# A change to a kernel

A Trainium2 kernel in Tile for eight cores. Each change is traced through the code before it is run; then its result is given, and at the end why.

## The inputs

From the reference program:

~~~python
kernel_name = 'mk_adj_resnorm_d4_adj_r2_62e921'
~~~

The reference program's inputs, by name, type and shape, before any split over the cores:

~~~text
x: bfloat16 [64, 128, 128]
adj: bfloat16 [64, 128, 128]
L0_gnn_Wq: bfloat16 [128, 128]
L0_gnn_Wk: bfloat16 [128, 128]
L0_gnn_Wv: bfloat16 [128, 128]
L1_gnn_W_l: bfloat16 [128, 128]
L1_gnn_W_r: bfloat16 [128, 128]
L1_gnn_w_attn: bfloat16 [16]
L2_gnn_W1: bfloat16 [256, 128]
L2_gnn_b1: bfloat16 [128]
L2_gnn_W2: bfloat16 [128, 128]
L2_gnn_b2: bfloat16 [128]
L2_gnn_gamma: bfloat16 [128]
L2_gnn_beta: bfloat16 [128]
L3_gnn_weight: bfloat16 [128, 128]
L3_gnn_bias: bfloat16 [128]
~~~

## The kernel

This version passes the check below.

~~~python
from contextlib import ExitStack
import concourse.bass as bass
from concourse import mybir
from concourse.libnrt import PhysicalAddress, get_dma_mask_from_physical, logical_to_physical_core_id
FP32 = mybir.dt.float32
BF16 = mybir.dt.bfloat16
FP16 = mybir.dt.float16
AF = mybir.ActivationFunctionType
ALU = mybir.AluOpType
AX = mybir.AxisListType
G = 8
P = 128
NCH = 10
E = NCH * P
PIECES = [(0, 512), (512, 512), (1024, 256)]
BIG = -1.0e30
EPS = 1e-5
SLOPE = 0.2
def input_shard_spec():
    ax = ("core_a", "core_b", "hbm")
    return {"x": (ax, None, None), "adj": (ax, None, None)}
def kernel(tc, ins, outs):
    nc = tc.nc
    out = outs[0]
    nc.scalar.preload_act_table_set("natural_log_exp_and_others")
    with (
        tc.sbuf_pool(name="const", bufs=1) as cp,
        tc.sbuf_pool(name="keep", bufs=1) as kp,
        tc.psum_pool(name="psum", bufs=1) as psum,
    ):
      x4 = kp.tile([P, G, P], BF16, name="x4")
      with ExitStack() as work:
        wp, bp, w3, w4 = [work.enter_context(tc.sbuf_pool(name=n, bufs=b)) for n, b in (("work", 2), ("big", 1), ("w3", 3), ("w4", 4))]
        X = kp.tile([P, G, P], BF16, name="X")
        A = kp.tile([P, G, P], BF16, name="A")
        adj = ins["adj"].rearrange("g i j -> i g j")
        xin = ins["x"].rearrange("g n h -> n g h")
        def load(name, shape, src, eng):
            t = cp.tile(shape, BF16, name=name)
            eng.dma_start(out=t[:], in_=src)
            return t
        nc.sync.dma_start(out=A[:, 0:4, :], in_=adj[:, 0:4, :])
        nc.scalar.dma_start(out=X[:, 0:4, :], in_=xin[:, 0:4, :])
        Wq = load("Wq", [P, P], ins["L0_gnn_Wq"][:, :], nc.sync)
        Wk = load("Wk", [P, P], ins["L0_gnn_Wk"][:, :], nc.scalar)
        Wv = load("Wv", [P, P], ins["L0_gnn_Wv"][:, :], nc.sync)
        nc.sync.dma_start(out=A[:, 4:8, :], in_=adj[:, 4:8, :])
        nc.scalar.dma_start(out=X[:, 4:8, :], in_=xin[:, 4:8, :])
        Wl = load("Wl", [P, P], ins["L1_gnn_W_l"][:, :], nc.sync)
        Wr = load("Wr", [P, P], ins["L1_gnn_W_r"][:, :], nc.sync)
        rows = cp.tile([1, 6, P], BF16, name="rows")
        nc.sync.dma_start(out=rows[:, 5, 0:16], in_=ins["L1_gnn_w_attn"][:].unsqueeze(0))
        W1 = load("W1", [P, 2, P], ins["L2_gnn_W1"].rearrange("(a h) k -> h a k", a=2), nc.sync)
        W2 = load("W2", [P, P], ins["L2_gnn_W2"][:, :], nc.sync)
        for k, nm in enumerate(["L2_gnn_b1", "L2_gnn_b2", "L2_gnn_gamma", "L2_gnn_beta", "L3_gnn_bias"]):
            nc.sync.dma_start(out=rows[:, k, :], in_=ins[nm][:].unsqueeze(0))
        W3 = load("W3", [P, P], ins["L3_gnn_weight"][:, :], nc.sync)
        ones = cp.tile([P, P], BF16, name="ones")
        nc.vector.memset(ones[:], 1.0)
        ident = cp.tile([P, P], BF16, name="ident")
        nc.gpsimd.affine_select(out=ident[:], in_=ones[:], pattern=[[-1, P]], compare_op=ALU.is_equal, fill=0.0, base=0, channel_multiplier=1)
        U = cp.tile([P, P], BF16, name="U")
        nc.gpsimd.affine_select(out=U[:], in_=ones[:], pattern=[[1, P]], compare_op=ALU.is_gt, fill=0.0, base=0, channel_multiplier=-1)
        iota = cp.tile([P, E + 2], FP16, name="iota")
        nc.gpsimd.iota(iota[:], pattern=[[1, E + 2]], base=0, channel_multiplier=0, allow_small_or_imprecise_dtypes=True)
        icol = cp.tile([P, 1], BF16, name="icol")
        nc.gpsimd.iota(icol[:], pattern=[[1, 1]], base=1, channel_multiplier=1, allow_small_or_imprecise_dtypes=True)
        blk = cp.tile([P, 32], BF16, name="blk")
        nc.gpsimd.affine_select(out=blk[:], in_=ones[:, 0:32], pattern=[[-16, 32]], compare_op=ALU.is_ge, fill=0.0, base=0, channel_multiplier=1)
        nc.gpsimd.affine_select(out=blk[:], in_=blk[:], pattern=[[16, 32]], compare_op=ALU.is_ge, fill=0.0, base=15, channel_multiplier=-1)
        epsc = cp.tile([P, 1], FP32, name="epsc")
        nc.vector.memset(epsc[:], EPS)
        one_c = cp.tile([P, 1], FP32, name="one_c")
        nc.vector.memset(one_c[:], 1.0)
        ones16 = cp.tile([P, 1], BF16, name="ones16")
        nc.vector.memset(ones16[:], 1.0)
        C = cp.tile([P, P], BF16, name="C")
        nc.vector.tensor_scalar(out=C[:], in0=ident[:], scalar1=-1.0 / P, scalar2=None, op0=ALU.add)
        icolp = cp.tile([P, 32], BF16, name="icolp")
        icoln = cp.tile([P, 32], BF16, name="icoln")
        def mm(o, l, r, start=True, stop=True, **kw):
            nc.tensor.matmul(o, lhsT=l, rhs=r, start=start, stop=stop, **kw)
        Mqk = cp.tile([P, P], BF16, name="Mqk")
        WvTC = cp.tile([P, P], BF16, name="WvTC")
        WlrT = cp.tile([P, 2, P], BF16, name="WlrT")
        colsf = cp.tile([P, 8], FP32, name="colsf")
        W2c = cp.tile([P, P], BF16, name="W2c")
        W3c = cp.tile([P, P], BF16, name="W3c")
        gC = cp.tile([P, P], BF16, name="gC")
        b2c = cp.tile([P, 1], FP32, name="b2c")
        bg = cp.tile([P, 2], BF16, name="bg")
        cb = cp.tile([P, 2], BF16, name="cb")
        rows2 = cp.tile([2, P], BF16, name="rows2")
        biasC = cp.tile([1, P], BF16, name="biasC")
        b1row = cp.tile([1, 2, P], BF16, name="b1row")
        wblk = cp.tile([P, 32], BF16, name="wblk")
        wblk8 = cp.tile([P, 32], BF16, name="wblk8")
        Wsl = cp.tile([P, 32], BF16, name="Wsl")
        def prep0():
            wps = sm([P, 512])
            mm(wps[:, 0:128], Wq[:], Wk[:])
            nc.scalar.mul(out=Mqk[:], in_=wps[:, 0:128], mul=float(P) ** -0.5)
            mm(wps[:, 128:256], Wv[:], C[:])
            nc.scalar.copy(out=WvTC[:], in_=wps[:, 128:256])
        def prep1():
            wps = sm([P, 512])
            mm(wps[:, 0:128], Wl[:], ident[:])
            mm(wps[:, 128:256], Wr[:], ident[:])
            nc.scalar.copy(out=WlrT[:].rearrange("p a b -> p (a b)"), in_=wps[:, 0:256])
            nc.gpsimd.iota(icolp[:], pattern=[[0, 32]], base=P, channel_multiplier=-1, allow_small_or_imprecise_dtypes=True)
            nc.gpsimd.tensor_scalar(out=icoln[:], in0=icolp[:], scalar1=-1.0, scalar2=None, op0=ALU.mult)
            wex = cp.tile([1, 8, 16], BF16, name="wex")
            nc.gpsimd.tensor_copy(out=wex[:], in_=rows[:, 5, 0:16].unsqueeze(1).to_broadcast([1, 8, 16]))
            mm(wps[:, 256:257], wex[:].rearrange("o h f -> o (h f)"), ones[0:1, 0:1])
            nc.vector.tensor_copy(out=colsf[:, 5:6], in_=wps[:, 256:257])
            nc.vector.tensor_scalar(out=wblk[:], in0=blk[:], scalar1=colsf[:, 5:6], scalar2=None, op0=ALU.mult)
            nc.vector.tensor_scalar(out=wblk8[:], in0=wblk[:], scalar1=1.0 - SLOPE, scalar2=None, op0=ALU.mult)
            mm(wps[:, 288:320], Wl[:], wblk[:])
            nc.vector.tensor_scalar(out=Wsl[:], in0=wps[:, 288:320], scalar1=SLOPE, scalar2=None, op0=ALU.mult)
        def prep2():
            rw = cp.tile([1, 5, P], BF16, name="rw")
            nc.gpsimd.tensor_copy(out=rw[:], in_=rows[:, 0:5, :])
            for src0, dst in ((W2, W2c), (W3, W3c)):
                src = wp.tile([P, P], BF16, name="wsrc")
                nc.gpsimd.tensor_copy(out=src[:], in_=src0[:])
                m = cp.tile([P, 1], FP32, name="wm")
                nc.vector.tensor_reduce(out=m[:], in_=src[:], axis=AX.X, op=ALU.add)
                nc.vector.tensor_scalar(out=m[:], in0=m[:], scalar1=1.0 / P, scalar2=None, op0=ALU.mult)
                nc.vector.tensor_scalar(out=dst[:], in0=src[:], scalar1=m[:], scalar2=None, op0=ALU.subtract)
            rps = sm([P, 512])
            for k in (1, 2, 3):
                mm(rps[:, 300 + k : 301 + k], rw[:, k, :], ones[0:1, 0:1])
            nc.vector.tensor_copy(out=colsf[:, 1:4], in_=rps[:, 301:304])
            nc.vector.tensor_copy(out=cb[:, 0:1], in_=rps[:, 301:302])
            mm(rps[:, 308:309], rw[:, 4, :], ones[0:1, 0:1])
            nc.vector.tensor_copy(out=cb[:, 1:2], in_=rps[:, 308:309])
            nc.vector.tensor_scalar(out=gC[:], in0=C[:], scalar1=colsf[:, 2:3], scalar2=None, op0=ALU.mult)
            mm(rps[:, 310:311], C[:], cb[:, 0:1])
            nc.vector.tensor_copy(out=b2c[:], in_=rps[:, 310:311])
            nc.vector.tensor_copy(out=bg[:, 0:1], in_=colsf[:, 3:4])
            nc.vector.tensor_tensor(out=bg[:, 1:2], in0=b2c[:], in1=colsf[:, 2:3], op=ALU.mult)
            mm(rps[0:2, 0:128], bg[:], C[:])
            nc.vector.tensor_copy(out=rows2[:], in_=rps[0:2, 0:128])
            mm(rps[0:1, 128:256], cb[:, 1:2], C[:])
            nc.vector.tensor_copy(out=biasC[:], in_=rps[0:1, 128:256])
            nc.vector.memset(b1row[:], 0.0)
            nc.vector.tensor_copy(out=b1row[:, 0, :], in_=rw[:, 0, :])
        deg = cp.tile([P, G], FP32, name="deg")
        degb = cp.tile([P, G], BF16, name="degb")
        lo = cp.tile([P, G], FP32, name="lo")
        hi = cp.tile([P, G], FP32, name="hi")
        him1 = cp.tile([P, G], FP32, name="him1")
        half = cp.tile([P, G], FP32, name="half")
        nmid = cp.tile([P, G], FP32, name="nmid")
        dn = cp.tile([P, G], FP32, name="dn")
        R = kp.tile([P, G, P], FP16, name="R")
        x1 = kp.tile([P, G, P], BF16, name="x1")
        x2 = kp.tile([P, G, P], BF16, name="x2")
        x3 = kp.tile([P, G, P], BF16, name="x3")
        AnT = kp.tile([P, G, P], BF16, name="AnT")
        fmine = kp.tile([P, 16], BF16, name="fmine")
        fall = kp.tile([P, 8, 16], BF16, name="fall")
        fint = kp.tile([P, 1], mybir.dt.int32, name="fint")
        SI, SJ, SIT = [None] * G, [None] * G, [None] * G
        class Banks:
            def __init__(self, *ids):
                self.ids, self.k = ids, 0
            def __call__(self, shape=(P, 4, P), dt=FP32):
                i = self.ids[self.k % len(self.ids)]
                self.k += 1
                return psum.tile(list(shape), dt, name=f"bank{i}")
        zx, zy, sm = Banks(0, 1), Banks(2), Banks(3, 4)
        scb = Banks(5, 6, 7)
        def flat(ap):
            return ap.rearrange("p a b -> p (a b)")
        def evac(eng, o, i):
            if eng == "act":
                nc.scalar.copy(out=o, in_=i)
            else:
                nc.vector.tensor_copy(out=o, in_=i)
        def rsqrt_act(t, src, n, bias):
            nc.scalar.activation(out=t, in_=src, func=AF.Ln, bias=bias, scale=1.0 / n)
            nc.scalar.activation(out=t, in_=t, func=AF.Exp, scale=-0.5)
        def ln_graph(y, dst):
            sq = wp.tile([P, P], BF16, name="sq")
            ss = w4.tile([P, 1], FP32, name="ss")
            nc.scalar.activation(out=sq[:], in_=y, func=AF.Square, accum_out=ss[:])
            rsqrt_act(ss[:], ss[:], P, epsc[:])
            nc.vector.tensor_scalar(out=dst, in0=y, scalar1=ss[:], scalar2=None, op0=ALU.mult)
        def transpose4(src, name, m):
            ps = m([P, 4, P], BF16)
            for k in range(4):
                nc.tensor.transpose(ps[:, k, :], src[:, k, :], ident[:])
            t = wp.tile([P, 4, P], BF16, name=name)
            evac("act", t[:], ps[:])
            return t
        def degrees(q):
            s = slice(4 * q, 4 * q + 4)
            nc.vector.tensor_reduce(out=deg[:, s], in_=A[:, s, :], axis=AX.X, op=ALU.add)
            nc.vector.tensor_copy(out=degb[:, s], in_=deg[:, s])
            lops = sm([P, 4])
            mm(lops[:, 0:4], U[:], degb[:, s])
            nc.vector.tensor_copy(out=lo[:, s], in_=lops[:, 0:4])
            nc.vector.tensor_tensor(out=hi[:, s], in0=lo[:, s], in1=deg[:, s], op=ALU.add)
            nc.vector.tensor_scalar(out=him1[:, s], in0=hi[:, s], scalar1=-1.0, scalar2=None, op0=ALU.add)
            if True:
                nc.vector.tensor_scalar(out=half[:, s], in0=deg[:, s], scalar1=0.5, scalar2=None, op0=ALU.mult)
                nc.vector.scalar_tensor_tensor(out=nmid[:, s], in0=lo[:, s], scalar=-1.0, in1=half[:, s], op0=ALU.mult, op1=ALU.subtract)
                nc.vector.tensor_scalar(out=nmid[:, s], in0=nmid[:, s], scalar1=0.5, scalar2=None, op0=ALU.add)
            nc.scalar.activation(out=dn[:, s], in_=deg[:, s], func=AF.Ln, bias=one_c[:], scale=1.0)
            nc.scalar.activation(out=dn[:, s], in_=dn[:, s], func=AF.Exp, scale=-0.5)
        def structure(g, z):
            t = wp.tile([P, E], FP16, name="sit_t")
            si = kp.tile([P, E], BF16, name=f"SI{g}")
            nc.scalar.activation(out=t[:], in_=iota[:, 0:E], func=AF.Abs, bias=nmid[:, g : g + 1])
            nc.vector.tensor_scalar(out=si[:], in0=t[:], scalar1=half[:, g : g + 1], scalar2=None, op0=ALU.is_lt)
            cum = wp.tile([P, P], FP16, name="cum")
            nc.vector.tensor_tensor_scan(out=cum[:], data0=A[:, g, :], data1=A[:, g, :], initial=lo[:, g : g + 1], op0=ALU.add, op1=ALU.bypass)
            nc.vector.tensor_tensor(out=R[:, g, :], in0=cum[:], in1=A[:, g, :], op=ALU.mult)
            ie = (scb if g < 4 else sm)([P, NCH])
            for c in range(NCH):
                mm(ie[:, c : c + 1], si[:, c * P : (c + 1) * P], icol[:])
            ies = kp.tile([P, NCH], FP32, name=f"ies{g}")
            nc.scalar.copy(out=ies[:], in_=ie[:, 0:NCH])
            sit = kp.tile([P, NCH, P], BF16, name=f"SIT{g}")
            for c in range(NCH):
                nc.gpsimd.tensor_scalar(out=sit[:, c, :], in0=iota[:, 1 : P + 1], scalar1=ies[:, c : c + 1], scalar2=None, op0=ALU.is_equal)
            yield
            sj = kp.tile([P, E], BF16, name=f"SJ{g}")
            for (o, w) in PIECES:
                ps = flat(z()[:])
                mm(ps[:, 0:w], R[:, g, :], si[:, o : o + w])
                nc.vector.tensor_tensor(out=sj[:, o : o + w], in0=ps[:, 0:w], in1=iota[:, o + 1 : o + w + 1], op=ALU.is_equal)
                yield
            SI[g], SJ[g], SIT[g] = si, sj, sit
        def layer0(q, z, m):
            g0 = 4 * q
            mbias = wp.tile([P, 4, P], BF16, name="mbias")
            nc.vector.tensor_scalar(out=mbias[:], in0=A[:, g0 : g0 + 4, :], scalar1=0.0, scalar2=BIG, op0=ALU.is_equal, op1=ALU.mult)
            xT = transpose4(X[:, g0 : g0 + 4, :], "xT", m)
            if q == 0:
                prep0()
            yield
            tps = z()
            mm(flat(tps[:]), Mqk[:], flat(xT[:]))
            TT = wp.tile([P, 4, P], BF16, name="TT")
            evac("act", TT[:], tps[:])
            yield
            lps = z()
            for k in range(4):
                mm(lps[:, k, :], TT[:, k, :], xT[:, k, :], True, False)
                mm(lps[:, k, :], ident[:], mbias[:, k, :], False, True)
            nmx = wp.tile([P, 4], FP32, name="nmx")
            nc.vector.tensor_reduce(out=nmx[:], in_=lps[:], axis=AX.X, op=ALU.max, negate=True)
            yield
            pe = wp.tile([P, 4, P], BF16, name="pe")
            sm = wp.tile([P, 4], FP32, name="sm")
            for k in range(4):
                nc.scalar.activation(out=pe[:, k, :], in_=lps[:, k, :], func=AF.Exp, bias=nmx[:, k : k + 1], accum_out=sm[:, k : k + 1])
            nc.vector.reciprocal(out=sm[:], in_=sm[:])
            yield
            pr = wp.tile([P, 4, P], BF16, name="pr")
            for k in range(4):
                nc.vector.scalar_tensor_tensor(out=pr[:, k, :], in0=pe[:, k, :], scalar=sm[:, k : k + 1], in1=A[:, g0 + k, :], op0=ALU.mult, op1=ALU.add)
            yield
            pT = transpose4(pr, "pT", m)
            yield
            px = z()
            for k in range(4):
                mm(px[:, k, :], X[:, g0 + k, :], pT[:, k, :])
            pxT = wp.tile([P, 4, P], BF16, name="pxT")
            evac("act", pxT[:], px[:])
            yield
            y = z()
            for k in range(4):
                mm(y[:, k, :], pxT[:, k, :], WvTC[:], True, False)
                mm(y[:, k, :], xT[:, k, :], C[:], False, True)
            sq = wp.tile([P, P], BF16, name="sq")
            ss = wp.tile([P, 4], FP32, name="ss0")
            for k in range(4):
                nc.scalar.activation(out=sq[:], in_=y[:, k, :], func=AF.Square, accum_out=ss[:, k : k + 1])
            rsqrt_act(ss[:], ss[:], P, epsc[:])
            for k in range(4):
                nc.scalar.activation(out=x1[:, g0 + k, :], in_=y[:, k, :], func=AF.Copy, scale=ss[:, k : k + 1])
            yield
        GLR, PEXP = {}, {}
        def layer1_scores(q, z_, m):
            g0 = 4 * q
            xT = transpose4(x1[:, g0 : g0 + 4, :], "x1T", m)
            yield
            Glr = wp.tile([P, 4, 2, P], BF16, name="Glr")
            for k2 in range(2):
                ps = z_((P, 2, 2, P))
                for k in range(2):
                    mm(flat(ps[:, k]), xT[:, 2 * k2 + k, :], flat(WlrT[:]))
                evac("act", Glr[:, 2 * k2 : 2 * k2 + 2], ps[:])
                yield
            GLR[q] = Glr
            sl_ps = m([P, 4, 32])
            for k in range(4):
                mm(sl_ps[:, k, :], xT[:, k, :], Wsl[:])
            sl = wp.tile([P, 4, 32], BF16, name="sl")
            evac("act", sl[:], sl_ps[:])
            reset = bp.tile([P, E + 1], BF16, name="reset")
            nc.vector.memset(reset[:, 0:1], 0.0)
            nc.vector.memset(reset[:, E : E + 1], 0.0)
            scs = [scb([P, 512]) for i in range(3)]
            for (o, w), ps in zip([(1, 512), (513, 512), (1025, 255)], scs):
                for k in range(4):
                    mm(ps[32 * k : 32 * k + 32, 0:w], icolp[:], SI[g0 + k][:, o : o + w], True, False, tile_position=(0, 32 * k))
                for k in range(4):
                    mm(ps[32 * k : 32 * k + 32, 0:w], icoln[:], SI[g0 + k][:, o - 1 : o + w - 1], False, True, tile_position=(0, 32 * k))
                nc.scalar.mul(out=reset[:, o : o + w], in_=ps[:, 0:w], mul=-BIG)
                yield
            mrun = bp.tile([P, E], FP32, name="mrun")
            def score(p, lz):
                (o, w), sc = PIECES[p], scs[p]
                for k in range(4):
                    mm(sc[32 * k : 32 * k + 32, 0:w], sl[:, k, :], SJ[g0 + k][:, o : o + w], True, False, tile_position=(0, 32 * k))
                for k in range(4):
                    mm(sc[32 * k : 32 * k + 32, 0:w], wblk8[:], lz[:, k, 0:w], False, True, tile_position=(0, 32 * k))
                init = -1.0e30 if o == 0 else mrun[:, o - 1 : o]
                nc.vector.tensor_tensor_scan(out=mrun[:, o : o + w], data0=reset[:, o : o + w], data1=sc[:, 0:w], initial=init, op0=ALU.add, op1=ALU.max)
            pend = None
            for p, (o, w) in enumerate(PIECES):
                lz = wp.tile([P, 4, 512], BF16, name="lz")
                for k in range(4):
                    g = g0 + k
                    z = flat(z_()[:])
                    mm(z[:, 0:w], Glr[:, k, 1, :], SI[g][:, o : o + w], True, False)
                    mm(z[:, 0:w], Glr[:, k, 0, :], SJ[g][:, o : o + w], False, True)
                    nc.scalar.activation(out=lz[:, k, 0:w], in_=z[:, 0:w], func=AF.Relu)
                    if k == 1 and pend:
                        score(*pend)
                    yield
                pend = (p, lz)
            score(*pend)
            yield
            nc.vector.tensor_tensor_scan(out=mrun[:, ::-1], data0=reset[:, E:0:-1], data1=mrun[:, ::-1], initial=-1.0e30, op0=ALU.add, op1=ALU.max)
            yield
            pexp = wp.tile([P, E], BF16, name="pexp")
            for (o, w), sc in zip(PIECES, scs):
                nc.vector.tensor_tensor(out=mrun[:, o : o + w], in0=sc[:, 0:w], in1=mrun[:, o : o + w], op=ALU.subtract)
                nc.scalar.activation(out=pexp[:, o : o + w], in_=mrun[:, o : o + w], func=AF.Exp)
            PEXP[q] = pexp
            yield
        bv, bu, bh, bz, by, bb, ba, bl = [Banks(i) for i in (2, 3, 4, 0, 1, 5, 6, 7)]
        def probs(q):
            pexp = PEXP[q]
            V = wp.tile([P, 4, NCH, 136], BF16, name="V")
            VS[q] = V
            for (c0, n) in [(0, 8), (8, 2)]:
                ps = bv((P, 8, P), BF16)
                for c in range(n):
                    nc.tensor.transpose(ps[:, c, :], pexp[:, (c0 + c) * P : (c0 + c + 1) * P], ident[:])
                nc.vector.tensor_copy(
                    out=V[:, :, c0 : c0 + n, 128:136],
                    in_=ps[:, 0:n, :].rearrange("p c (g h) -> p g c h", g=4)[:, :, :, 0:8],
                )
                yield
        VS = {}
        def stream(q):
            g0 = 4 * q
            Glr, V = GLR[q], VS[q]
            hs, sqs, sitrs, ybs, Hijs = [None] * 4, [None] * 4, [None] * 4, [None] * 4, [None] * 4
            def values(k, p):
                c0, n = [(0, 4), (4, 4), (8, 2)][p]
                ps = bv()
                for c in range(n):
                    mm(ps[:, c, :], SJ[g0 + k][:, (c0 + c) * P : (c0 + c + 1) * P], Glr[:, k, 1, :])
                nc.vector.tensor_tensor(
                    out=V[:, k, c0 : c0 + n, 0:128].rearrange("p c (h f) -> p c h f", h=8),
                    in0=ps[:, 0:n, :].rearrange("p c (h f) -> p c h f", h=8),
                    in1=V[:, k, c0 : c0 + n, 128:136].unsqueeze(3).to_broadcast([P, n, 8, 16]),
                    op=ALU.mult,
                )
            def scatter(k):
                g = g0 + k
                u = bu([P, 136])
                for c in range(NCH):
                    mm(u[:], SIT[g][:, c, :], V[:, k, c, :], c == 0, c == NCH - 1)
                rd = wp.tile([P, 8], FP32, name="rd")
                nc.vector.reciprocal(out=rd[:], in_=u[:, 128:136])
                r = wp.tile([P, P], BF16, name="r")
                nc.vector.tensor_tensor(out=r[:].rearrange("p (h f) -> p h f", h=8), in0=u[:, 0:128].rearrange("p (h f) -> p h f", h=8), in1=rd[:].unsqueeze(2).to_broadcast([P, 8, 16]), op=ALU.mult)
                r2 = wp.tile([P, P], BF16, name="r2")
                nc.vector.scalar_tensor_tensor(out=r2[:], in0=r[:], scalar=SLOPE, in1=r[:], op0=ALU.mult, op1=ALU.max)
                y1 = wp.tile([P, P], FP32, name="y1")
                nm = wp.tile([P, 1], FP32, name="nm")
                nc.vector.scalar_tensor_tensor(out=y1[:], in0=r2[:], scalar=1.0, in1=x1[:, g, :], op0=ALU.mult, op1=ALU.add, accum_out=nm[:])
                nc.vector.tensor_scalar(out=nm[:], in0=nm[:], scalar1=-1.0 / P, scalar2=None, op0=ALU.mult)
                sq = wp.tile([P, P], BF16, name="sq")
                ss = w4.tile([P, 1], FP32, name="ss")
                nc.scalar.activation(out=sq[:], in_=y1[:], func=AF.Square, bias=nm[:], accum_out=ss[:])
                rsqrt_act(ss[:], ss[:], P, epsc[:])
                nc.vector.tensor_scalar(out=x2[:, g, :], in0=y1[:], scalar1=nm[:], scalar2=ss[:], op0=ALU.add, op1=ALU.mult)
            def hij(k):
                ps = bh([P, 2, P])
                mm(ps[:, 0, :], x2[:, g0 + k, :], ident[:])
                xT = wp.tile([P, P], BF16, name="x2T")
                evac("act", xT[:], ps[:, 0, :])
                mm(flat(ps[:]), xT[:], flat(W1[:]), True, False)
                mm(flat(ps[:]), ones[0:1, :], flat(b1row[:]), False, True)
                Hijs[k] = w3.tile([P, 2, P], BF16, name="Hij")
                evac("act", Hijs[k][:], ps[:])
            def za(k, p):
                g = g0 + k
                o, w = PIECES[p]
                if p == 0:
                    hs[k] = w3.tile([P, E], BF16, name="h")
                z = flat(bz()[:])
                mm(z[:, 0:w], Hijs[k][:, 0, :], SI[g][:, o : o + w], True, False)
                mm(z[:, 0:w], Hijs[k][:, 1, :], SJ[g][:, o : o + w], False, True)
                if True:
                    nc.scalar.activation(out=hs[k][:, o : o + w], in_=z[:, 0:w], func=AF.Relu)
            def yt(k, p):
                o, w = PIECES[p]
                if p == 0:
                    sqs[k] = w3.tile([P, E], BF16, name="sqT")
                yT = flat(by()[:])
                mm(yT[:, 0:w], W2c[:], hs[k][:, o : o + w])
                nc.scalar.activation(out=sqs[k][:, o : o + w], in_=yT[:, 0:w], func=AF.Square, bias=b2c[:])
            def rstd(k):
                var = bu([P, NCH])
                for c in range(NCH):
                    mm(var[:, c : c + 1], sqs[k][:, c * P : (c + 1) * P], ones16[:])
                re = wp.tile([P, NCH], FP32, name="re")
                rsqrt_act(re[:], var[:, 0:NCH], P, epsc[:])
                sitrs[k] = w3.tile([P, NCH, P], BF16, name="sitr")
                nc.gpsimd.tensor_tensor(out=sitrs[k][:], in0=SIT[g0 + k][:], in1=re[:].unsqueeze(2).to_broadcast([P, NCH, P]), op=ALU.mult)
            def yb(k, p):
                c0, n = [(0, 4), (4, 4), (8, 2)][p]
                if p == 0:
                    ybs[k] = w3.tile([P, NCH, P], BF16, name="yb")
                ps = bb()
                for c in range(n):
                    mm(ps[:, c, :], hs[k][:, (c0 + c) * P : (c0 + c + 1) * P], W2c[:])
                evac("dve", ybs[k][:, c0 : c0 + n, :], ps[:, 0:n, :])
            def agg(k):
                g = g0 + k
                ag = ba([P, P + 1])
                for c in range(NCH):
                    mm(ag[:, 0:P], ybs[k][:, c, :], sitrs[k][:, c, :], c == 0, c == NCH - 1)
                for c in range(NCH):
                    mm(ag[:, P : P + 1], sitrs[k][:, c, :], ones16[:], c == 0, c == NCH - 1)
                dr = wp.tile([P, 2], BF16, name="dr")
                nc.vector.tensor_copy(out=dr[:, 0:1], in_=deg[:, g : g + 1])
                nc.vector.tensor_copy(out=dr[:, 1:2], in_=ag[:, P : P + 1])
                aggT = wp.tile([P, P], BF16, name="aggT")
                evac("act", aggT[:], ag[:, 0:P])
                mm(ag[0:2, 0:P], dr[:], ident[:])
                drow = wp.tile([2, P], BF16, name="drow")
                nc.vector.tensor_copy(out=drow[:], in_=ag[0:2, 0:P])
                y = bl([P, P])[:]
                mm(y, ident[:], x2[:, g, :], True, False)
                mm(y, aggT[:], gC[:], False, False)
                mm(y, drow[:], rows2[:], False, True)
                ln_graph(y, x3[:, g, :])
            def layer3(k):
                g = g0 + k
                px = ba([P, P])[:]
                mm(px, x3[:, g, :], AnT[:, g, :])
                pxT = wp.tile([P, P], BF16, name="px3T")
                evac("act", pxT[:], px)
                y = bl([P, P])[:]
                mm(y, ident[:], x3[:, g, :], True, False)
                mm(y, ones[0:1, :], biasC[:], False, False)
                mm(y, pxT[:], W3c[:], False, True)
                ln_graph(y, x4[:, g, :])
            return values, scatter, hij, za, yt, rstd, yb, agg, layer3
        def pipeline():
            fs = [stream(0), None]
            def f(i, g, *a):
                fs[g // 4][i](g % 4, *a)
            for step in range(12):
                if step == 3:
                    yield from probs(1)
                    fs[1] = stream(1)
                def on(lag):
                    return 0 <= step - lag < 8
                for p in range(3):
                    if on(0):
                        f(0, step, p)
                    if on(2):
                        f(3, step - 2, p)
                    if on(3):
                        f(4, step - 3, p)
                        f(6, step - 3, p)
                    if p == 0 and on(1):
                        f(1, step - 1)
                    if p == 1 and on(4):
                        f(7, step - 4)
                        f(8, step - 4)
                    yield
                if on(1):
                    f(2, step - 1)
                if on(3):
                    f(5, step - 3)
                yield step
        def norm_adj(q):
            g0 = 4 * q
            B = wp.tile([P, 4, P], BF16, name="Bn")
            nc.gpsimd.tensor_tensor(out=B[:], in0=A[:, g0 : g0 + 4, :], in1=ident[:].unsqueeze(1).to_broadcast([P, 4, P]), op=ALU.add)
            nc.gpsimd.tensor_tensor(out=B[:], in0=B[:], in1=dn[:, g0 : g0 + 4].unsqueeze(2).to_broadcast([P, 4, P]), op=ALU.mult)
            ps = sm([P, 4, P], BF16)
            for k in range(4):
                nc.tensor.transpose(ps[:, k, :], B[:, k, :], ident[:])
            nc.vector.tensor_tensor(out=AnT[:, g0 : g0 + 4, :], in0=ps[:], in1=dn[:, g0 : g0 + 4].unsqueeze(2).to_broadcast([P, 4, P]), op=ALU.mult)
        def chain(*gens):
            for gg in gens:
                yield from gg
        def call(f, *a):
            f(*a)
            yield
        def run(*pairs):
            live = [list(p) for p in pairs]
            while live:
                for p in list(live):
                    for _ in range(p[1]):
                        try:
                            next(p[0])
                        except StopIteration:
                            live.remove(p)
                            break
        def check_edges(cc):
            t = wp.tile([P, G, P], BF16, name="chk")
            nc.gpsimd.tensor_tensor(out=t[:], in0=A[:], in1=A[:], op=ALU.mult)
            nc.gpsimd.tensor_tensor(out=t[:], in0=t[:], in1=A[:], op=ALU.subtract)
            v = wp.tile([P, 1], FP32, name="chkv")
            nc.scalar.activation(out=t[:], in_=t[:], func=AF.Abs, accum_out=v[:])
            vio = wp.tile([P, G + 1], BF16, name="vio")
            nc.vector.tensor_copy(out=vio[:, 0:G], in_=degb[:])
            nc.vector.tensor_copy(out=vio[:, G : G + 1], in_=v[:])
            tot = bu([P, G + 1])
            mm(tot[:], ones[:], vio[:])
            f9 = wp.tile([P, G + 1], FP32, name="f9")
            nc.vector.tensor_scalar(out=f9[:, 0:G], in0=tot[:, 0:G], scalar1=float(E), scalar2=None, op0=ALU.is_gt)
            nc.vector.tensor_scalar(out=f9[:, G : G + 1], in0=tot[:, G : G + 1], scalar1=0.0, scalar2=None, op0=ALU.is_gt)
            nc.vector.memset(fmine[:], 0.0)
            nc.vector.tensor_reduce(out=fmine[:, 0:1], in_=f9[:], axis=AX.X, op=ALU.max)
            inc = cc.remote_dma_broadcast_einops(fall[:], fmine[:], remote_sem=cc.sems[2], repeat="R p f -> S p R f")
            cc.wait_inc(cc.sems[2], inc, acquire=[fall[:]])
            fm = wp.tile([P, 1], FP32, name="fm")
            nc.vector.tensor_reduce(out=fm[:], in_=fall[:, :, 0:1].rearrange("p r f -> p (r f)"), axis=AX.X, op=ALU.max)
            nc.vector.tensor_copy(out=fint[:], in_=fm[:])
        def dense(dp, dq):
            def t_(shape, dt, name):
                return dp.tile(shape, dt, name=name)
            def p_(shape, dt=FP32, name="bank6"):
                return dq.tile(shape, dt, name=name)
            def copy(dst_, src_):
                nc.vector.tensor_copy(out=dst_, in_=src_)
            def transposed(src_, name):
                ps = p_([P, P], BF16, "bank7")
                nc.tensor.transpose(ps[:], src_, ident[:])
                r = t_([P, P], BF16, name)
                copy(r[:], ps[:])
                return r
            def lnorm(y, dst_):
                sq = t_([P, P], BF16, "dsq")
                ss = t_([P, 1], FP32, "dss")
                nc.scalar.activation(out=sq[:], in_=y, func=AF.Square, accum_out=ss[:])
                rsqrt_act(ss[:], ss[:], P, epsc[:])
                nc.vector.tensor_scalar(out=dst_, in0=y, scalar1=ss[:], scalar2=None, op0=ALU.mult)
            bmask = t_([32, P], BF16, "bmask")
            bps = p_([32, P], BF16, "bank7")
            nc.tensor.transpose(bps[:], blk[:], ident[:])
            copy(bmask[:], bps[:])
            b2p = p_([1, P])
            mm(b2p[:], cb[:, 0:1], C[:])
            b2row = t_([1, P], BF16, "b2row")
            copy(b2row[:], b2p[:])
            for g in range(G):
                Ag = A[:, g, :]
                AT = transposed(Ag, "dAT")
                dg = t_([P, 1], FP32, "ddg")
                nc.vector.tensor_reduce(out=dg[:], in_=Ag, axis=AX.X, op=ALU.add)
                mb = t_([P, P], BF16, "dmb")
                nc.vector.tensor_scalar(out=mb[:], in0=Ag, scalar1=0.0, scalar2=BIG, op0=ALU.is_equal, op1=ALU.mult)
                xT = transposed(X[:, g, :], "dxT")
                ps = p_([P, P])
                mm(ps[:], Mqk[:], xT[:])
                TT = t_([P, P], BF16, "dTT")
                copy(TT[:], ps[:])
                lp = p_([P, P])
                mm(lp[:], TT[:], xT[:], True, False)
                mm(lp[:], ident[:], mb[:], False, True)
                nmx = t_([P, 1], FP32, "dnmx")
                nc.vector.tensor_reduce(out=nmx[:], in_=lp[:], axis=AX.X, op=ALU.max, negate=True)
                pe = t_([P, P], BF16, "dpe")
                sm_ = t_([P, 1], FP32, "dsm")
                nc.scalar.activation(out=pe[:], in_=lp[:], func=AF.Exp, bias=nmx[:], accum_out=sm_[:])
                nc.vector.reciprocal(out=sm_[:], in_=sm_[:])
                pr = t_([P, P], BF16, "dpr")
                nc.vector.scalar_tensor_tensor(out=pr[:], in0=pe[:], scalar=sm_[:], in1=Ag, op0=ALU.mult, op1=ALU.add)
                pT = transposed(pr[:], "dpT")
                ps = p_([P, P])
                mm(ps[:], X[:, g, :], pT[:])
                pxT = t_([P, P], BF16, "dpxT")
                copy(pxT[:], ps[:])
                y = p_([P, P])
                mm(y[:], pxT[:], WvTC[:], True, False)
                mm(y[:], xT[:], C[:], False, True)
                X1 = t_([P, P], BF16, "dX1")
                lnorm(y[:], X1[:])
                xT = transposed(X1[:], "dxT")
                GlT = t_([P, P], FP32, "dGlT")
                GrT = t_([P, P], FP32, "dGrT")
                Gr = t_([P, P], BF16, "dGr")
                for dst_, l, r in ((GlT, WlrT[:, 0, :], xT[:]), (GrT, WlrT[:, 1, :], xT[:]), (Gr, xT[:], WlrT[:, 1, :])):
                    ps = p_([P, P])
                    mm(ps[:], l, r)
                    copy(dst_[:], ps[:])
                resT = t_([P, P], BF16, "dresT")
                with tc.For_i(0, P, 1) as i:
                    col = bass.ds(i, 1)
                    zz = t_([P, P], FP32, "dz")
                    nc.vector.tensor_scalar(out=zz[:], in0=GlT[:], scalar1=GrT[:, col], scalar2=None, op0=ALU.add)
                    lz = t_([P, P], BF16, "dlz")
                    nc.vector.scalar_tensor_tensor(out=lz[:], in0=zz[:], scalar=SLOPE, in1=zz[:], op0=ALU.mult, op1=ALU.max)
                    sel = t_([P, 32], BF16, "dsel")
                    copy(sel[:], ident[:, col].to_broadcast([P, 32]))
                    ar = p_([32, P])
                    mm(ar[:], sel[:], Ag)
                    arow = t_([32, P], FP32, "darow")
                    copy(arow[:], ar[:])
                    sc = p_([32, P])
                    mm(sc[:], wblk[:], lz[:])
                    em = t_([32, P], FP32, "dem")
                    nc.vector.tensor_tensor(out=em[:], in0=sc[:], in1=arow[:], op=ALU.mult)
                    nc.vector.tensor_scalar(out=arow[:], in0=arow[:], scalar1=0.0, scalar2=BIG, op0=ALU.is_equal, op1=ALU.mult)
                    nc.vector.tensor_tensor(out=em[:], in0=em[:], in1=arow[:], op=ALU.add)
                    nm = t_([32, 1], FP32, "dnm")
                    nc.vector.tensor_reduce(out=nm[:], in_=em[:], axis=AX.X, op=ALU.max, negate=True)
                    es = t_([32, 1], FP32, "des")
                    nc.scalar.activation(out=em[:], in_=em[:], func=AF.Exp, bias=nm[:], accum_out=es[:])
                    nc.vector.reciprocal(out=es[:], in_=es[:])
                    aa = t_([32, P], BF16, "daa")
                    nc.vector.tensor_scalar(out=aa[:], in0=em[:], scalar1=es[:], scalar2=None, op0=ALU.mult)
                    ap_ = p_([P, 32], BF16, "bank7")
                    nc.tensor.transpose(ap_[:], aa[:], ident[0:32, 0:32])
                    aT = t_([P, 32], BF16, "daT")
                    copy(aT[:], ap_[:])
                    o = p_([32, P])
                    mm(o[:], aT[:], Gr[:])
                    om = t_([32, P], BF16, "dom")
                    nc.vector.tensor_tensor(out=om[:], in0=o[:], in1=bmask[:], op=ALU.mult)
                    oc = p_([P, 1])
                    mm(oc[:], om[:], ones[0:32, 0:1])
                    copy(resT[:, col], oc[:])
                r = transposed(resT[:], "dr")
                r2 = t_([P, P], BF16, "dr2")
                nc.vector.scalar_tensor_tensor(out=r2[:], in0=r[:], scalar=SLOPE, in1=r[:], op0=ALU.mult, op1=ALU.max)
                y = p_([P, P])
                xT = transposed(X1[:], "dxT")
                r2T = transposed(r2[:], "dr2T")
                mm(y[:], xT[:], C[:], True, False)
                mm(y[:], r2T[:], C[:], False, True)
                X2 = t_([P, P], BF16, "dX2")
                lnorm(y[:], X2[:])
                xT = transposed(X2[:], "dxT")
                HiT = t_([P, P], FP32, "dHiT")
                HjT = t_([P, P], FP32, "dHjT")
                ps = p_([P, P])
                mm(ps[:], W1[:, 0, :], xT[:], True, False)
                mm(ps[:], b1row[:, 0, :], ones[0:1, :], False, True)
                copy(HiT[:], ps[:])
                ps = p_([P, P])
                mm(ps[:], W1[:, 1, :], xT[:])
                copy(HjT[:], ps[:])
                aggT = t_([P, P], BF16, "daggT")
                with tc.For_i(0, P, 1) as i:
                    col = bass.ds(i, 1)
                    h = t_([P, P], BF16, "dh")
                    nc.vector.tensor_scalar(out=h[:], in0=HjT[:], scalar1=HiT[:, col], scalar2=0.0, op0=ALU.add, op1=ALU.max)
                    y = p_([P, P])
                    mm(y[:], h[:], W2c[:], True, False)
                    mm(y[:], ones[0:1, :], b2row[:], False, True)
                    yb_ = t_([P, P], BF16, "dyb")
                    lnorm(y[:], yb_[:])
                    oc = p_([P, 1])
                    mm(oc[:], yb_[:], AT[:, col])
                    copy(aggT[:, col], oc[:])
                dr = t_([P, 2], BF16, "ddr")
                nc.vector.memset(dr[:], 0.0)
                copy(dr[:, 0:1], dg[:])
                ps = p_([2, P])
                mm(ps[:], dr[:], ident[:])
                drow = t_([2, P], BF16, "ddrow")
                copy(drow[:], ps[:])
                y = p_([P, P])
                mm(y[:], ident[:], X2[:], True, False)
                mm(y[:], aggT[:], gC[:], False, False)
                mm(y[:], drow[:], rows2[:], False, True)
                X3 = t_([P, P], BF16, "dX3")
                lnorm(y[:], X3[:])
                rs = t_([P, 1], FP32, "drs")
                nc.vector.tensor_scalar(out=rs[:], in0=dg[:], scalar1=1.0, scalar2=None, op0=ALU.add)
                iz = t_([P, 1], FP32, "diz")
                nc.vector.tensor_scalar(out=iz[:], in0=rs[:], scalar1=0.0, scalar2=None, op0=ALU.is_equal)
                nc.vector.tensor_tensor(out=rs[:], in0=rs[:], in1=iz[:], op=ALU.add)
                nc.scalar.activation(out=rs[:], in_=rs[:], func=AF.Ln)
                nc.scalar.activation(out=rs[:], in_=rs[:], func=AF.Exp, scale=-0.5)
                nc.vector.tensor_scalar(out=iz[:], in0=iz[:], scalar1=-1.0, scalar2=1.0, op0=ALU.mult, op1=ALU.add)
                nc.vector.tensor_tensor(out=rs[:], in0=rs[:], in1=iz[:], op=ALU.mult)
                B = t_([P, P], BF16, "dB")
                nc.vector.tensor_tensor(out=B[:], in0=Ag, in1=ident[:], op=ALU.add)
                nc.vector.tensor_scalar(out=B[:], in0=B[:], scalar1=rs[:], scalar2=None, op0=ALU.mult)
                BT = transposed(B[:], "dBT")
                nc.vector.tensor_scalar(out=BT[:], in0=BT[:], scalar1=rs[:], scalar2=None, op0=ALU.mult)
                ps = p_([P, P])
                mm(ps[:], X3[:], BT[:])
                pxT = t_([P, P], BF16, "dpxT")
                copy(pxT[:], ps[:])
                y = p_([P, P])
                mm(y[:], ident[:], X3[:], True, False)
                mm(y[:], ones[0:1, :], biasC[:], False, False)
                mm(y[:], pxT[:], W3c[:], False, True)
                lnorm(y[:], x4[:, g, :])
        bufs = [nc.dram_tensor(f"gather{q}", [8, 4, P, P], BF16) for q in range(5)]
        def send(cc, q, n):
            total = 0
            for lg in range(8):
                ps, pd = [logical_to_physical_core_id(c, 0, trn_type="TRN2") for c in (lg, 0)]
                total += bin(get_dma_mask_from_physical(ps, pd)).count("1")
            for arm in tc.SwitchCoreId([mybir.EngineType.Pool, mybir.EngineType.SP], n=256):
                r = arm.logical % 8
                dst = logical_to_physical_core_id(arm.logical - r, arm.node_id_4 & 1, trn_type="TRN2")
                pa = PhysicalAddress.from_phys(dst)
                cc.remote_dma(
                    bufs[n][r].rearrange("g n f -> n g f"),
                    x4[:, 4 * q : 4 * q + 4, :],
                    remote_sem=cc.sems[n],
                    pid=pa.pnc,
                    routing_id=pa.rid,
                    dma_engine_mask=get_dma_mask_from_physical(arm.pa.phys, dst),
                )
                if r == 0:
                    cc.wait_inc(cc.sems[n], total, acquire=[bufs[n][:]])
                    o = out.rearrange("(r q g) n f -> q r (g n f)", r=8, q=2)[q]
                    nc.sync.dma_start(out=o, in_=bufs[n].rearrange("r g n f -> r (g n f)"))
        degrees(0)
        run((layer0(0, zx, sm), 1), (chain(*[structure(g, zy) for g in range(2)], call(degrees, 1), *[structure(g, zy) for g in range(2, 4)], call(prep1), call(norm_adj, 0)), 2))
        run((layer1_scores(0, zx, zx), 1), (layer0(1, sm, sm), 1), (chain(*[structure(g, zy) for g in range(4, 8)], call(norm_adj, 1), call(prep2)), 1))
        with tc.collective(replica_groups=[list(range(8))], shared_outs=[b[:] for b in bufs] + [fall[:]], sems=5) as cc:
            run((probs(0), 1), (layer1_scores(1, zx, zx), 2))
            for step in pipeline():
                if step == 4:
                    check_edges(cc)
                if step in (7, 11):
                    send(cc, step // 11, 3 * (step // 11))
            work.close()
            bad = nc.values_load(fint[0:1, 0:1], min_val=0, max_val=1)
            with tc.If(bad > 0):
                with tc.sbuf_pool(name="dense", bufs=1) as dp:
                    dense(dp, psum)
                send(cc, 0, 1)
                send(cc, 1, 4)
~~~

## The check

Each version is built for the chip and then run in the instruction-level simulator with its race detector on. The run must end, and the outputs must be finite and agree with the reference within bounds. A version can fail by a data race, a semaphore race, a deadlock, NaN or inf, wrong values, a read of memory that it has not written, or a refusal by the build. The simulator fills memory that was never written with NaN and refuses most reads of bytes that still belong to an earlier tile. Tile gives a tile its slot at its first write; tiles of one tag take their slots in the order in which the code first writes them, while other ready work may be reordered; a deadlock over slots is found when the kernel is built.

## Change 1, to the kernel above

~~~diff
--- before.py
+++ after.py
@@ -10,9 +10,9 @@
 AX = mybir.AxisListType
 G = 8
 P = 128
-NCH = 10
+NCH = 9
 E = NCH * P
-PIECES = [(0, 512), (512, 512), (1024, 256)]
+PIECES = [(0, 512), (512, 512), (1024, 128)]
 BIG = -1.0e30
 EPS = 1e-5
 SLOPE = 0.2
@@ -305,7 +305,7 @@
             nc.vector.memset(reset[:, 0:1], 0.0)
             nc.vector.memset(reset[:, E : E + 1], 0.0)
             scs = [scb([P, 512]) for i in range(3)]
-            for (o, w), ps in zip([(1, 512), (513, 512), (1025, 255)], scs):
+            for (o, w), ps in zip([(1, 512), (513, 512), (1025, 127)], scs):
                 for k in range(4):
                     mm(ps[32 * k : 32 * k + 32, 0:w], icolp[:], SI[g0 + k][:, o : o + w], True, False, tile_position=(0, 32 * k))
                 for k in range(4):
@@ -349,7 +349,7 @@
             pexp = PEXP[q]
             V = wp.tile([P, 4, NCH, 136], BF16, name="V")
             VS[q] = V
-            for (c0, n) in [(0, 8), (8, 2)]:
+            for (c0, n) in [(0, 8), (8, 1)]:
                 ps = bv((P, 8, P), BF16)
                 for c in range(n):
                     nc.tensor.transpose(ps[:, c, :], pexp[:, (c0 + c) * P : (c0 + c + 1) * P], ident[:])
@@ -364,7 +364,7 @@
             Glr, V = GLR[q], VS[q]
             hs, sqs, sitrs, ybs, Hijs = [None] * 4, [None] * 4, [None] * 4, [None] * 4, [None] * 4
             def values(k, p):
-                c0, n = [(0, 4), (4, 4), (8, 2)][p]
+                c0, n = [(0, 4), (4, 4), (8, 1)][p]
                 ps = bv()
                 for c in range(n):
                     mm(ps[:, c, :], SJ[g0 + k][:, (c0 + c) * P : (c0 + c + 1) * P], Glr[:, k, 1, :])
@@ -380,7 +380,8 @@
                 for c in range(NCH):
                     mm(u[:], SIT[g][:, c, :], V[:, k, c, :], c == 0, c == NCH - 1)
                 rd = wp.tile([P, 8], FP32, name="rd")
-                nc.vector.reciprocal(out=rd[:], in_=u[:, 128:136])
+                nc.vector.tensor_scalar(out=rd[:], in0=u[:, 128:136], scalar1=1e-6, scalar2=None, op0=ALU.max)
+                nc.vector.reciprocal(out=rd[:], in_=rd[:])
                 r = wp.tile([P, P], BF16, name="r")
                 nc.vector.tensor_tensor(out=r[:].rearrange("p (h f) -> p h f", h=8), in0=u[:, 0:128].rearrange("p (h f) -> p h f", h=8), in1=rd[:].unsqueeze(2).to_broadcast([P, 8, 16]), op=ALU.mult)
                 r2 = wp.tile([P, P], BF16, name="r2")
@@ -429,7 +430,7 @@
                 sitrs[k] = w3.tile([P, NCH, P], BF16, name="sitr")
                 nc.gpsimd.tensor_tensor(out=sitrs[k][:], in0=SIT[g0 + k][:], in1=re[:].unsqueeze(2).to_broadcast([P, NCH, P]), op=ALU.mult)
             def yb(k, p):
-                c0, n = [(0, 4), (4, 4), (8, 2)][p]
+                c0, n = [(0, 4), (4, 4), (8, 1)][p]
                 if p == 0:
                     ybs[k] = w3.tile([P, NCH, P], BF16, name="yb")
                 ps = bb()
~~~

### Trace

1. The diff, hunk by hunk.
   - `NCH` goes 10 to 9, so `E` goes 1280 to 1152, and the last entry of `PIECES` becomes (1024, 128). This touches every tile sized by E or NCH, `iota`, and the threshold in `check_edges`.
   - The reset windows: the third becomes (1025, 127), touching `reset`, `SI` and bank 5.
   - `probs`: the second chunk group becomes (8, 1), touching `V` and bank 2.
   - `values`: the third group becomes (8, 1), touching `V`, `SJ` and bank 2.
   - `scatter`: `rd` is now written by a max with 1e-6 from PSUM, then inverted in place.
   - `yb`: the third group becomes (8, 1), touching `ybs` and bank 6's neighbour `bb`, which is bank 5.

2. Do the pieces cover the edge axis? 0..511, 512..1023 and 1024..1151 end exactly at 1152. In `structure`, `sj[:, o : o + w]` is written for all three, and `iota[:, o + 1 : o + w + 1]` last reads 1025..1152. `iota` has E + 2 = 1154 columns, so the read is in bounds. `sit` reads `iota[:, 1 : P + 1]`, unaffected. Values up to 1153 are whole numbers that FP16 holds exactly. The nine products `si[:, c * P : (c + 1) * P]` end at 1152, and `ie[:, 0:NCH]` copies columns 0..8, all written by the loop.

3. Does `reset` have a gap? It is [P, 1153]. Column 0 and column 1152 come from the memsets; the windows write 1..512, 513..1024 and 1025..1151. Every column has a writer. The `SI` reads are 1025..1151 and 1024..1150, inside 1152. The forward scan reads `reset[:, o : o + w]` up to 1151; the backward scan reads `reset[:, E:0:-1]`, columns 1152 down to 1, which is 1152 elements against `mrun[:, ::-1]` with 1152. The lengths agree.

4. Is the score part consistent in the last piece? `lz[:, k, 0:w]` is written with w = 128 and read with w = 128. The bank `scs[2]` had its columns 0..126 used for the reset, read by `nc.scalar.mul`, and now `sl` with start=True writes columns 0..127. Column 127 is opened by that start, as all columns are, and the second matmul adds to it. For row tiles at four partition offsets each matmul has its own 32-partition quadrant, which per the Trainium skill's PSUM page is its own zero region, so one group's start clears no other group. The scan's `initial` is `mrun[:, 1023:1024]`, written by piece 1.

5. Are chunk groups covered? In `probs` (0, 8) and (8, 1) write V's denominator columns for chunks 0..8; V has nine. For n = 1 the output is [P, 4, 1, 8] and the source view is `ps[:, 0:1, :]` rearranged to [P, 4, 1, 8]. The transpose reads `pexp[:, 1024:1152]`, which `zip(PIECES, scs)` filled. In `values`, (0, 4), (4, 4), (8, 1) fill columns 0..127 of the same nine chunks; the broadcast shape is [P, 1, 8, 16] on both sides. `yb` fills `ybs[k]` chunks 0..8. `hs` and `sqs` get 1152 columns from three pieces, and `rstd` reads nine slices. Nothing is left unwritten.

6. Are accumulation flags right? `scatter` and `agg` use `c == 0` and `c == NCH - 1`, so start falls on chunk 0 and stop on chunk 8. The second group in `agg`, column P, opens after the first has ended; its start clears bits but not data, so `ag[:, 0:P]` remains readable. No chain is left half-open.

7. Is the new pair on `rd` legal and ordered? The max reads PSUM as its single tensor input and writes FP32 SBUF [P, 8]; the reciprocal reads and writes `rd` in place on the same engine. The skill's Vector page says the pipeline drain does not itself protect a same-engine read-after-write, so a wait is needed; these are tracked tile accesses in ordinary Tile code, where the dependency is recorded and the wait emitted. Only one instruction now reads u's columns 128..135 before the next reads 0..127; the release of bank 3 still follows both.

8. Does the floor change a legal denominator? Each row's segment maximum is subtracted, so its greatest `pexp` is about exp(0) = 1 and the sum is near 1 or more. 1e-6 never binds for a row with an edge present. For a row with none in range, u is 0, so 0 times 1e6 gives 0, where a bare reciprocal of 0 would give inf.

9. What if a graph has more than 1152 edges? `lo` then exceeds E for late rows; their `si` is all zero, `SIT` misses them, and the fast path gives finite but wrong rows, thanks to step 8. A row cut at the end keeps its in-range segment with its own maximum. `check_edges` compares with `float(E)` = 1152, so the flag rises when the capacity is passed. The flag is broadcast to all eight cores and reduced by max, so all enter `tc.If` together. `dense` recomputes from `A` and `X` without E or NCH and `send` repeats into `bufs[1]` and `bufs[4]`, overwriting `out`. The values are therefore covered in both cases. The drawn edge counts are not printed, so whether this longer path, with two 128-trip loops per graph, is taken cannot be settled.

10. What about unused edge columns when fewer edges exist? For a padded column `SI` is zero; the reset difference at the boundary is 0 − (128 − i), at most −1, times 1e30, so a new segment begins. Its `pexp` is exp(0) = 1, and `SIT` is zero there because `ies` is 0 while the compare starts at 1. With exactly 1152 edges there is no pad, and the memset of column 1152 closes the backward scan.

11. Slots and space: every loop over `PIECES` still makes three trips, the chunk groups keep their counts, so tile() calls, tag order and bank rotation are unchanged. All E and NCH tiles shrink by a tenth. No semaphore or remote transfer depends on E, so the counts in `send` and the broadcast stand.

12. Weighing: no fault is found. The riskiest access is the last chunk with its shortened reset window; windows 1..1151 plus the memset of column E close it. The remaining doubt is a draw above 1152 edges, which line `scalar1=float(E)` sends to the dense path, whose run is then untested here. The forecast is a pass.

Verdict before the run: it passes the check (chance of passing: 84 in 100).

### Result

The version passed the check.

## Why change 1 passed

A near version produced NaN or inf:

~~~text
concourse.bass_interp.WorkerFailure: Worker process crashed during simulation: 1 (exit code 1), 2 (exit code 1), 3 (exit code 1), 5 (exit code 1), 7 (exit code 1)
Worker 1 raised bass_rust.NonfiniteError: rd_1137 has 128 nonfinite elements, 0.78125%
(The other workers' errors are in this exception's `raised`, and on stderr.)
~~~

From that version to this one:

~~~diff
--- before.py
+++ after.py
@@ -381,5 +381,6 @@
                     mm(u[:], SIT[g][:, c, :], V[:, k, c, :], c == 0, c == NCH - 1)
                 rd = wp.tile([P, 8], FP32, name="rd")
-                nc.vector.reciprocal(out=rd[:], in_=u[:, 128:136])
+                nc.vector.tensor_scalar(out=rd[:], in0=u[:, 128:136], scalar1=1e-6, scalar2=None, op0=ALU.max)
+                nc.vector.reciprocal(out=rd[:], in_=rd[:])
                 r = wp.tile([P, P], BF16, name="r")
                 nc.vector.tensor_tensor(out=r[:].rearrange("p (h f) -> p h f", h=8), in0=u[:, 0:128].rearrange("p (h f) -> p h f", h=8), in1=rd[:].unsqueeze(2).to_broadcast([P, 8, 16]), op=ALU.mult)
~~~

The place likeliest to break is the denominator of a row whose edges all lie past slot 1151. Such a row has no one in `SIT`, so `u[:, 128:136]` is exactly 0. The near version inverted that directly, and five workers stopped; worker 1's message names `rd_1137` with 128 nonfinite elements. 128 elements at 0.78125% means 128 of 16384, not of the 1024 that `rd` holds; 16384 is the size of the broadcast [P, 8, 16] that the multiply into `r` reads, so the count fits one row, 8 heads times 16 (likely; the message does not name rows). The passing kernel used the same bare reciprocal at E = 1280, so rows without any edge are not the likely source; the cut to 1152 is.

The `ALU.max` with 1e-6 gives rd = 1e6, and 0 times 1e6 is 0, so the fast path stays finite. Real rows hold a term exp(0) = 1 and are not touched. The fast result is still wrong for such a graph; the compare with `float(E)` follows the cut to 1152, raises the flag on all eight cores, and `dense` recomputes x4 and the second sends rewrite `out`. The deciding rule, from the message, is that a nonfinite value that an instruction reads from a tile of the fast path stops the run, even one that the dense path would replace. The rest follows from the code.

On a chip. No chip run of this version is shown, and a pass in the simulator leaves that open.

The trace in hindsight. Steps 8 and 9 decided it: the floor keeps an empty row finite and the flag leads to `dense`. Step 4 is false in "row tiles at four partition offsets": `tile_position=(0, 32 * k)` varies the column position, so these are column tiles, which the skill page allows in one bank on disjoint partitions. Its quadrant argument stands. The near message all but settles step 9's open doubt: some graphs very likely exceed 1152 edges, so the dense path ran in the passing version. Step 12 put the risk at the last chunk; the near run shows it at the empty rows' reciprocal.

To carry over. When a fixed capacity is cut and a fallback redoes overflowing cases, check that the abandoned fast path stays finite for items wholly past the cut, and that the overflow test uses the new capacity.
